# Gated graph recurrence, layer norms and a normalised graph convolution

A Trainium2 kernel in raw Bass, and a series of changes to it. Each change is traced through the code, then its result is given.

Each round takes `CH` = 4 chains of two graphs through `L` = 5 gated recurrent updates, so a round has `STEPS` = 20 slots `k`; the second half, a layer norm and a graph convolution with its residual sum, runs for the previous round in the same slots. The body is traced for round -1 (`START`), round 0 (`FIRST`), a loop of steady rounds, round `ROUNDS - 1` (`LAST_ROUND`) and round `ROUNDS` (`END`), and the plans say in which slot each chain's extra work falls. PE does transposes and matmuls into eight PSUM banks, ACT does high halves, gates and norms, DVE does low halves, statistics and gate arithmetic, Pool does `roots`, some low halves, small sums and `zh`, and sp moves data. Semaphores alone order the engines: `q.wait(s, per_round, count)` waits for `r * per_round + count`, and emits nothing when `count` is not above the last one recorded in `seen` for that semaphore in that round.

## The inputs

The reference program's inputs, by name, type and shape:

~~~text
x: float32 [32, 256, 128]
adj: float32 [32, 256, 256]
nodemask: float32 [32, 256]
L0_gnn_weight: float32 [5, 128, 128]
L0_gnn_w_ih: float32 [384, 128]
L0_gnn_w_hh: float32 [384, 128]
L0_gnn_b_ih: float32 [384]
L0_gnn_b_hh: float32 [384]
L1_gnn_weight: float32 [128, 128]
L1_gnn_bias: float32 [128]
~~~

## The kernel

This version passes the check below.

~~~python
import concourse.bass as bass
from concourse import mybir
from contextlib import ExitStack
def build(nc, x, adj, nodemask, w_msg, w_ih, w_hh, b_ih, b_hh, w_conv, b_conv, out):
    F32 = mybir.dt.float32
    F32R = mybir.dt.float32r
    ALU = mybir.AluOpType
    ACT = mybir.ActivationFunctionType
    AX = mybir.AxisListType
    B, N, D = x.shape
    L = w_msg.shape[0]
    P = 128
    K = N // P
    GB = 2
    T = GB * K
    COLS = T * P
    CH = 4
    ROUNDS = B // (GB * CH)
    STEPS = L * CH
    LAST = (L - 1) * CH
    ALL = STEPS * ROUNDS
    EPS = 1e-5
    NQ = 3
    x_v = x.rearrange("b n d -> (b n) d").rearrange("(g t p) d -> g p t d", t=T, p=P)
    out_v = out.rearrange("b n d -> (b n) d").rearrange("(g t p) d -> g p t d", t=T, p=P)
    adj_v = adj.rearrange("b n j -> (b n) j").rearrange("(g t p) j -> g p t j", t=T, p=P)
    ctx = ExitStack()
    with ctx:
        def sb(name, shape, dt=F32):
            return ctx.enter_context(nc.sbuf_tensor(name, shape, dt))
        def per_chain(name, shape, dt=F32, n=CH):
            return [sb(f"{name}{i}", shape, dt) for i in range(n)]
        def bank(name):
            return ctx.enter_context(nc.psum_tensor(name, [P, COLS], F32))
        def sem(name):
            return ctx.enter_context(nc.semaphore(name))
        ident = sb("ident", [P, P])
        minus_half = sb("minus_half", [P, 2 * T])
        eps = sb("eps", [P, 2 * T])
        zero = sb("zero", [P, T])
        w_conv_f = sb("w_conv_f", [P, P])
        n_mask_rows = B * K
        small_rows = sb("small_rows", [n_mask_rows + 2 * NQ, P])
        small_cols = sb("small_cols", [P, n_mask_rows + 2 * NQ])
        mask_cols = small_cols[:, 0:n_mask_rows]
        b_ih_cols = small_cols[:, n_mask_rows:n_mask_rows + NQ]
        b_hh_cols = small_cols[:, n_mask_rows + NQ:n_mask_rows + 2 * NQ]
        b_rz = sb("b_rz", [P, 2])
        b_out = sb("b_out", [P, T, P])
        u_hi = sb("u_hi", [P, L, NQ * P], F32R)
        u_lo = sb("u_lo", [P, L, NQ * P], F32R)
        v_hi = sb("v_hi", [P, NQ * P], F32R)
        v_lo = sb("v_lo", [P, NQ * P], F32R)
        c_hi = sb("c_hi", [P, P], F32R)
        c_lo = sb("c_lo", [P, P], F32R)
        h = per_chain("h", [P, COLS])
        h_hi = per_chain("h_hi", [P, COLS], F32R)
        h_lo = per_chain("h_lo", [P, COLS], F32R)
        h_end_all = sb("h_end_all", [P, CH * COLS])
        h_end = [h_end_all[:, c * COLS:(c + 1) * COLS] for c in range(CH)]
        n_hi = per_chain("n_hi", [P, T, P], F32R)
        n_lo = per_chain("n_lo", [P, T, P], F32R)
        edge = per_chain("edge", [P, T, N], F32R)
        h0 = per_chain("h0", [P, T, P])
        adj_a = per_chain("adj_a", [P, T, N], n=2)
        adj_b = per_chain("adj_b", [P, T, N])
        x2 = per_chain("x2", [P, T, P])
        h2_all = sb("h2_all", [P, 2 * COLS])
        h2 = [h2_all[:, i * COLS:(i + 1) * COLS].rearrange("p (t d) -> p t d", t=T) for i in range(2)]
        h2_hi = per_chain("h2_hi", [P, T, P], F32R)
        h2_lo = per_chain("h2_lo", [P, T, P], F32R)
        at_hi = per_chain("at_hi", [P, GB, K, N], F32R)
        at_lo = per_chain("at_lo", [P, GB, K, N], F32R)
        g_hi, g_lo = ([a[c][:, 0, :, :].rearrange("p k n -> p (k n)") for c in range(CH)] for a in (at_hi, at_lo))
        W3 = NQ * P
        w_ih_rows = h_end_all[:, 0:W3].rearrange("p (q e) -> p q e", q=NQ)
        w_hh_rows = h_end_all[:, W3:2 * W3].rearrange("p (q e) -> p q e", q=NQ)
        w_ih_t = h_end_all[:, 2 * W3:3 * W3]
        w_msg_rows = h_end_all[:, 3 * W3:3 * W3 + L * P].rearrange("p (l e) -> p l e", l=L)
        w_msg_t = h2_all[:, 0:L * P]
        p_hi = per_chain("p_hi", [P, COLS], F32R, n=2)
        p_lo = per_chain("p_lo", [P, COLS], F32R, n=2)
        r_g = per_chain("r_g", [P, COLS], n=2)
        z_g = per_chain("z_g", [P, COLS], n=2)
        cand = per_chain("cand", [P, COLS], n=2)
        zh = per_chain("zh", [P, COLS], n=2)
        st1 = per_chain("st1", [P, T, 6])
        st2 = per_chain("st2", [P, T, 6])
        mv1 = per_chain("mv1", [P, 2, T])
        mv2 = per_chain("mv2", [P, 3, T])
        spare = sb("spare", [P, 1])
        inv1 = per_chain("inv1", [P, T])
        inv2 = per_chain("inv2", [P, 2 * T])
        shift1 = per_chain("shift1", [P, T])
        shift2 = per_chain("shift2", [P, T])
        ps_hn = [bank("ps_hn0"), bank("ps_hn1")]
        ps_r, ps_z, ps_in, ps_p, ps_t, ps_x = (bank(n) for n in ("ps_r", "ps_z", "ps_in", "ps_p", "ps_t", "ps_x"))
        in_x1 = [sem(f"in_x1_{c}") for c in range(CH)]
        in_a1 = [sem(f"in_a1_{c}") for c in range(CH)]
        in_x2 = [sem(f"in_x2_{c}") for c in range(CH)]
        in_a2 = [sem(f"in_a2_{c}") for c in range(CH)]
        stored = [sem(f"stored_{c}") for c in range(CH)]
        in_w, in_msg, in_small, in_bias = sem("in_w"), sem("in_msg"), sem("in_small"), sem("in_bias")
        t_ready, p_ready, r_ready, z_ready, gates_ready = (
            sem(n) for n in ("t_ready", "p_ready", "r_ready", "z_ready", "gates_ready"))
        hend_t, adj_t, g_ready, y_ready = (sem(n) for n in ("hend_t", "adj_t", "g_ready", "y_ready"))
        t_hi, p_split_hi, r_done, z_done, n_done = (
            sem(n) for n in ("t_hi", "p_split_hi", "r_done", "z_done", "n_done"))
        h_hi_done = sem("h_hi_done")
        n_hi_first = sem("n_hi_first")
        h0_done, ln2_done, adj_summed = sem("h0_done"), sem("ln2_done"), sem("adj_summed")
        h2_hi_done, at_hi_done, g_hi_done, y_done = (
            sem(n) for n in ("h2_hi_done", "at_hi_done", "g_hi_done", "y_done"))
        t_lo, p_split_lo, rhn_done, cand_done, zn_done, h_done = (
            sem(n) for n in ("t_lo", "p_split_lo", "rhn_done", "cand_done", "zn_done", "h_done"))
        st1_done, mv1_done, edge_done = (
            sem(n) for n in ("st1_done", "mv1_done", "edge_done"))
        x2_done, st2_done, mv2_done, h2_done, at_lo_done, g_lo_done = (
            sem(n) for n in ("x2_done", "st2_done", "mv2_done", "h2_done", "at_lo_done", "g_lo_done"))
        zh_done = sem("zh_done")
        h_lo_done = sem("h_lo_done")
        h_first, n_lo_first, ve1_done, inv1_done, ve2_done, inv2_done, x3_done, h2_lo_done, out_done = (
            sem(n) for n in ("h_first", "n_lo_first", "ve1_done", "inv1_done", "ve2_done", "inv2_done",
                             "x3_done", "h2_lo_done", "out_done"))
        mi1_done, shift1_done, mi2_done, shift2_done = (
            sem(n) for n in ("mi1_done", "shift1_done", "mi2_done", "shift2_done"))
        ident0, ident_done, const_done = sem("ident0"), sem("ident_done"), sem("const_done")
        wt_ready, wt_act, wt_dve, u_ready, u_hi_done, u_lo_done = (
            sem(n) for n in ("wt_ready", "wt_act", "wt_dve", "u_ready", "u_hi_done", "u_lo_done"))
        def slots(at, d):
            out = {}
            for c, k in enumerate(at):
                out.setdefault(k, []).append((c, d))
            return out
        def joined(*parts):
            out = {}
            for part in parts:
                for k, work in part.items():
                    out.setdefault(k, []).extend(work)
            return out
        CONV = {k: [(p[0], int(p[1]), int(p[2]), -1)] for k, p in enumerate(
            "h00 a00 h10 a01 h20 a10 h30 a11 a20 a21 a30 a31 g00 g10 y00 g20 y10 g30 y20 y30".split())}
        def products(text):
            out = {}
            for word in text.split():
                k, p = word.split(":")
                out.setdefault(int(k), []).append((p[0], int(p[1]), int(p[2]), 0 if p.endswith("'") else -1))
            return out
        CONV_LAST_MID = products("1:a00 2:a10 3:a11 4:a21 5:a30 9:g10 11:g20 13:g30 "
                                 "14:a00' 15:a01' 16:a11' 17:a21' 18:a31'")
        CONV_LAST = products("0:h00 1:a01 2:h10 3:a20 4:h20 5:a31 6:h30 7:g00 11:y00 12:y10 13:y20 14:y30 "
                             "15:a10' 16:a20' 17:a30' 18:h00' 19:h10'")
        CONV_END = products("0:h20 1:h30 2:g00 3:g10 4:y00 5:g20 6:y10 7:g30 8:y20 9:y30")
        STEADY = dict(
            conv=CONV, conv_mid={}, banks=[ps_x],
            sum_adj=slots([0, 1, 2, 4], -1), stats2=slots([2, 4, 6, 8], -1), norm2=slots([3, 5, 7, 9], -1),
            scale2=slots([5, 7, 9, 11], -1), split2=slots([6, 8, 10, 12], -1), bias=slots([5, 7, 9, 11], -1),
            stats1=slots([12, 14, 15, 17], 1), norm1=slots([13, 15, 16, 18], 1), edges=slots([16, 17, 18, 19], 1))
        START = dict(STEADY, **{name: {17: [(0, 1), (1, 1)]} for name in ("stats1", "norm1", "edges")})
        FIRST = dict(STEADY, stats1=joined(STEADY["stats1"], {0: [(2, 0)], 1: [(3, 0)]}),
                     norm1=joined(STEADY["norm1"], {0: [(2, 0)], 1: [(3, 0)]}),
                     edges=joined(STEADY["edges"], {0: [(2, 0)], 1: [(3, 0)]}))
        LAST_ROUND = dict(STEADY, conv=CONV_LAST, conv_mid=CONV_LAST_MID,
                          sum_adj=joined(STEADY["sum_adj"], slots([12, 13, 15, 16], 0)),
                          stats2=joined(STEADY["stats2"], {19: [(0, 0)]}))
        END = dict(STEADY, conv=CONV_END, banks=[ps_x, ps_r, ps_z, ps_in], sum_adj={},
                   stats2={0: [(1, -1)], 1: [(2, -1)], 2: [(3, -1)]}, norm2=slots([0, 1, 2, 3], -1),
                   scale2=slots([0, 1, 2, 3], -1), split2=slots([1, 2, 3, 4], -1), bias=slots([1, 2, 3, 4], -1))
        class Round:
            def __init__(self, eng, r, first=None, last=None):
                self.eng, self.r = eng, r
                self.least, self.most = (r, r) if first is None else (first, last)
                self.base, self.counts, self.seen = {}, {}, {}
                self.end = self.least == ROUNDS
                self.plan = {-1: START, 0: FIRST, ROUNDS - 1: LAST_ROUND, ROUNDS: END}.get(self.least, STEADY)
                self.products = [p for k in range(STEPS)
                                 for p in self.work("conv_mid", k) + self.work("conv", k)]
            def work(self, name, k):
                return [w for w in self.plan[name].get(k, []) if self.group(w[-1])]
            def bank(self, product):
                banks = self.plan["banks"]
                return banks[self.products.index(product) % len(banks)]
            def before(self, product):
                i = self.products.index(product) - len(self.plan["banks"])
                return self.products[i] if i >= 0 else None
            def step(self, k):
                return 0 <= self.least * STEPS + k and self.most * STEPS + k < ALL
            def group(self, d):
                return 0 <= self.least + d and self.most + d < ROUNDS
            def value(self, per_round, count):
                if isinstance(self.r, int):
                    return self.r * per_round + count
                assert self.least * per_round + count > 0, (per_round, count)
                if per_round not in self.base:
                    self.base[per_round] = self.eng.snap(self.r * per_round)
                key = per_round, count
                if key not in self.counts:
                    self.counts = {key: self.eng.snap(self.base[per_round] + count)}
                return self.counts[key]
            def wait(self, s, per_round, count):
                if self.most * per_round + count > 0 and count > self.seen.get(id(s), (s, count - 1))[1]:
                    self.seen[id(s)] = s, count
                    self.eng.wait_ge(s, self.value(per_round, count))
        def y_scaled(q, c):
            return r_g[c % 2][:].rearrange("p (t d) -> p t d", t=T) if q.end else h2[c % 2]
        def rounds(eng, body):
            body(Round(eng, -1))
            body(Round(eng, 0))
            with eng.Fori(1, ROUNDS - 1) as r:
                body(Round(eng, r, 1, ROUNDS - 2))
            body(Round(eng, ROUNDS - 1))
            body(Round(eng, ROUNDS))
        block = ctx.enter_context(nc.Block())
        @block.sync
        def _(sp):
            sp.dma_start(small_rows[0:n_mask_rows, :],
                         nodemask.rearrange("b (k p) -> (b k) p", p=P)).then_inc(in_small, 16)
            sp.dma_start(small_rows[n_mask_rows:n_mask_rows + NQ, :],
                         b_ih.rearrange("(q p) -> q p", p=P)).then_inc(in_small, 16)
            sp.dma_start(small_rows[n_mask_rows + NQ:n_mask_rows + 2 * NQ, :],
                         b_hh.rearrange("(q p) -> q p", p=P)).then_inc(in_small, 16)
            sp.dma_start(w_ih_rows, w_ih.rearrange("(q p) e -> p q e", p=P)).then_inc(in_w, 16)
            sp.dma_start(w_hh_rows, w_hh.rearrange("(q p) e -> p q e", p=P)).then_inc(in_w, 16)
            sp.dma_start(w_msg_rows, w_msg.rearrange("l d e -> d l e")).then_inc(in_msg, 16)
            def body(q):
                r = q.r
                if q.group(+1):
                    for c in range(CH):
                        q.wait(h_first, CH, c + 1)
                        sp.dma_start(h0[c][:], x_v[(r + 1) * CH + c]).then_inc(in_x1[c], 16)
                    for c in range(2):
                        q.wait(edge_done, CH, CH + c - 1)
                        sp.dma_start(adj_a[c][:], adj_v[(r + 1) * CH + c]).then_inc(in_a1[c], 16)
                if q.least == -1:
                    sp.dma_start(w_conv_f[:], w_conv).then_inc(in_bias, 16)
                    for t in range(T):
                        sp.dma_start(b_out[:, t, :],
                                     b_conv.rearrange("(o d) -> o d", o=1).broadcast_to((P, P))).then_inc(in_bias, 16)
                if q.group(0):
                    for c in range(CH):
                        q.wait(at_lo_done, GB * CH, -GB * CH + GB * (c + 1))
                        sp.dma_start(adj_b[c][:], adj_v[r * CH + c]).then_inc(in_a2[c], 16)
                if q.group(+1):
                    for c in range(2, CH):
                        q.wait(edge_done, CH, CH + c - 1)
                        sp.dma_start(adj_a[c - 2][:], adj_v[(r + 1) * CH + c]).then_inc(in_a1[c], 16)
                for c in range(CH + 1):
                    if q.group(-1) and c < CH:
                        q.wait(out_done, CH, -CH + c + 1)
                        sp.dma_start(out_v[(r - 1) * CH + c], x2[c][:]).then_inc(stored[c], 16)
                    if q.group(0) and c > 0:
                        q.wait(stored[c - 1], 16, 0)
                        sp.dma_start(x2[c - 1][:], x_v[r * CH + c - 1]).then_inc(in_x2[c - 1], 16)
            rounds(sp, body)
            for c in range(CH):
                sp.wait_ge(stored[c], 16 * ROUNDS)
        @block.tensor
        def _(pe):
            pe.wait_ge(ident_done, 1)
            pe.wait_ge(in_w, 32)
            for i in range(NQ):
                nc.tensor.transpose(ps_r[:, i * P:(i + 1) * P], w_ih_rows[:, i, :], ident[:])
            for i in range(NQ):
                last = nc.tensor.transpose(ps_z[:, i * P:(i + 1) * P], w_hh_rows[:, i, :], ident[:])
            last.then_inc(wt_ready, 1)
            pe.wait_ge(in_msg, 16)
            for l in range(L):
                ps = ps_in if l < 4 else ps_p
                last = nc.tensor.transpose(ps[:, l % 4 * P:(l % 4 + 1) * P], w_msg_rows[:, l, :], ident[:])
            last.then_inc(wt_ready, 1)
            pe.wait_ge(in_small, 48)
            n = n_mask_rows + 2 * NQ
            nc.tensor.transpose(ps_t[:, 0:n], small_rows[:], ident[0:n, 0:n]).then_inc(wt_ready, 1)
            pe.wait_ge(wt_act, 2)
            pe.wait_ge(wt_dve, 1)
            for l in range(L):
                if l >= 2:
                    pe.wait_ge(u_lo_done, l - 1)
                nc.tensor.matmul(ps_hn[l % 2][:, 0:NQ * P], w_msg_t[:, l * P:(l + 1) * P], w_ih_t,
                                 start=True, stop=True).then_inc(u_ready, 1)
            def mm3(o, w_hi, w_lo, m_hi, m_lo, start, stop):
                nc.tensor.matmul(o, w_hi, m_hi, start=start, stop=False)
                nc.tensor.matmul(o, w_hi, m_lo, start=False, stop=False)
                return nc.tensor.matmul(o, w_lo, m_hi, start=False, stop=stop)
            def gate_h(o, i, c, stop):
                w = slice(i * P, (i + 1) * P)
                return mm3(o[:], v_hi[:, w], v_lo[:, w], h_hi[c][:], h_lo[c][:], True, stop)
            def gate_m(o, i, l, k, start):
                w = slice(i * P, (i + 1) * P)
                return mm3(o[:], u_hi[:, l, w], u_lo[:, l, w], p_hi[k % 2][:], p_lo[k % 2][:], start, True)
            def hn_and_r(q, k):
                l, c = k // CH, k % CH
                if l:
                    q.wait(h_hi_done, LAST, k - CH + 1)
                    q.wait(h_lo_done, LAST, k - CH + 1)
                else:
                    q.wait(t_hi, STEPS, k + 1)
                    q.wait(t_lo, STEPS, k + 1)
                q.wait(rhn_done, STEPS, k - 1)
                gate_h(ps_hn[k % 2], 2, c, True)
                q.wait(r_done, STEPS, k)
                gate_h(ps_r, 0, c, False)
                q.wait(p_split_hi, STEPS, k + 1)
                q.wait(p_split_lo, STEPS, k + 1)
                gate_m(ps_r, 0, l, k, False).then_inc(r_ready, 1)
            def z_and_in(q, k):
                l, c = k // CH, k % CH
                q.wait(z_done, STEPS, k)
                gate_h(ps_z, 1, c, False)
                gate_m(ps_z, 1, l, k, False).then_inc(z_ready, 1)
                q.wait(cand_done, STEPS, k)
                gate_m(ps_in, 2, l, k, True).then_inc(gates_ready, 1)
            def aggregate(q, k):
                c = k % CH
                if k % STEPS < CH:
                    e = k // STEPS * CH + c + 1
                    q.wait(n_hi_first, CH, e)
                    q.wait(n_lo_first, CH, e)
                    q.wait(edge_done, CH, e)
                else:
                    q.wait(t_hi, STEPS, k + 1)
                    q.wait(t_lo, STEPS, k + 1)
                q.wait(p_split_hi, STEPS, k)
                q.wait(p_split_lo, STEPS, k)
                for b in range(GB):
                    for i in range(K):
                        t = b * K + i
                        o = ps_p[:, b * N:(b + 1) * N]
                        nc.tensor.matmul(o, n_hi[c][:, t, :], edge[c][:, t, :], start=(i == 0), stop=False)
                        last = nc.tensor.matmul(o, n_lo[c][:, t, :], edge[c][:, t, :],
                                                start=False, stop=(i == K - 1))
                last.then_inc(p_ready, 1)
            def transposes(q, k):
                c = k % CH
                if k % STEPS < CH:
                    q.wait(h0_done, CH, k // STEPS * CH + c + 1)
                else:
                    q.wait(h_done, STEPS, k - CH + 1)
                q.wait(t_hi, STEPS, k)
                q.wait(t_lo, STEPS, k)
                for t in range(T):
                    src = h0[c][:, t, :] if k % STEPS < CH else h[c][:, t * P:(t + 1) * P]
                    last = nc.tensor.transpose(ps_t[:, t * P:(t + 1) * P], src, ident[:])
                last.then_inc(t_ready, 1)
            def has_left(q, product):
                kind, c, b, d = product
                if kind == "h":
                    q.wait(x2_done, CH, CH * d + c + 1)
                elif kind == "a":
                    q.wait(at_hi_done, GB * CH, GB * (CH * d + c) + b + 1)
                    q.wait(at_lo_done, GB * CH, GB * (CH * d + c) + b + 1)
                elif kind == "g":
                    q.wait(g_hi_done, CH, CH * d + c + 1)
                    q.wait(g_lo_done, CH, CH * d + c + 1)
                else:
                    q.wait(y_done, CH, CH * d + c + 1)
            def second_conv(q, product):
                kind, c, b, d = product
                if q.before(product):
                    has_left(q, q.before(product))
                elif q.end:
                    q.wait(x2_done, CH, 2 - CH)
                    q.wait(z_done, STEPS, 0)
                    q.wait(cand_done, STEPS, 0)
                else:
                    q.wait(t_hi, STEPS, 2)
                ps = q.bank(product)
                if kind == "h":
                    q.wait(h_done, STEPS, STEPS * d + LAST + c + 1)
                    for t in range(T):
                        last = nc.tensor.transpose(ps[:, t * P:(t + 1) * P],
                                                   h_end[c][:, t * P:(t + 1) * P], ident[:])
                    last.then_inc(hend_t, 1)
                elif kind == "a":
                    q.wait(in_a2[c], 16, 16 * (d + 1))
                    for i in range(K):
                        for n in range(K):
                            last = nc.tensor.transpose(
                                ps[:, i * N + n * P:i * N + (n + 1) * P],
                                adj_b[c][:, b * K + n, i * P:(i + 1) * P], ident[:])
                    last.then_inc(adj_t, 1)
                elif kind == "g":
                    q.wait(h2_hi_done, CH, CH * d + c + 1)
                    q.wait(h2_lo_done, CH, CH * d + c + 1)
                    q.wait(at_hi_done, GB * CH, GB * (CH * d + c + 1))
                    q.wait(at_lo_done, GB * CH, GB * (CH * d + c + 1))
                    for b in range(GB):
                        for i in range(K):
                            last = mm3(ps[:, b * N:(b + 1) * N],
                                       h2_hi[c][:, b * K + i, :], h2_lo[c][:, b * K + i, :],
                                       at_hi[c][:, b, i, :], at_lo[c][:, b, i, :], i == 0, i == K - 1)
                    last.then_inc(g_ready, 1)
                else:
                    q.wait(g_hi_done, CH, CH * d + c + 1)
                    q.wait(g_lo_done, CH, CH * d + c + 1)
                    for t in range(T):
                        w = slice(t * P, (t + 1) * P)
                        last = mm3(ps[:, w], g_hi[c][:, w], g_lo[c][:, w], c_hi[:], c_lo[:], True, True)
                    last.then_inc(y_ready, 1)
            pe.wait_ge(u_hi_done, L)
            pe.wait_ge(u_lo_done, L)
            pe.wait_ge(wt_act, 3)
            pe.wait_ge(wt_dve, 5)
            def body(q):
                for k in range(STEPS):
                    if q.step(k):
                        hn_and_r(q, k)
                    if q.step(k + 1):
                        aggregate(q, k + 1)
                    for product in q.work("conv_mid", k):
                        second_conv(q, product)
                    if q.step(k):
                        z_and_in(q, k)
                    for product in q.work("conv", k):
                        second_conv(q, product)
                    if q.step(k + 2):
                        transposes(q, k + 2)
            rounds(pe, body)
        @block.scalar
        def _(act):
            act.wait_ge(wt_ready, 1)
            nc.scalar.activation(v_hi[:], ps_z[:, 0:NQ * P], ACT.Copy).then_inc(wt_act, 1)
            act.wait_ge(wt_ready, 2)
            nc.scalar.activation(w_msg_t[:, 0:COLS], ps_in[:], ACT.Copy)
            nc.scalar.activation(w_msg_t[:, COLS:L * P], ps_p[:, 0:L * P - COLS], ACT.Copy).then_inc(wt_act, 1)
            for l in range(L):
                act.wait_ge(u_ready, l + 1)
                nc.scalar.activation(u_hi[:, l, :], ps_hn[l % 2][:, 0:NQ * P], ACT.Copy).then_inc(u_hi_done, 1)
            act.wait_ge(in_bias, 16 * (1 + T))
            nc.scalar.activation(c_hi[:], w_conv_f[:], ACT.Copy).then_inc(wt_act, 1)
            act.wait_ge(wt_dve, 4)
            def hi(dst, src):
                return nc.scalar.activation(dst, src, ACT.Copy)
            def leave(q, product):
                kind, c, b, d = product
                ps = q.bank(product)
                if kind == "a":
                    q.wait(adj_summed, CH, CH * d + c + 1)
                    q.wait(adj_t, GB * CH, GB * (CH * d + c) + b + 1)
                    hi(at_hi[c][:, b, :, :].rearrange("p k n -> p (k n)"), ps[:]).then_inc(at_hi_done, 1)
                elif kind == "g":
                    q.wait(g_ready, CH, CH * d + c + 1)
                    hi(g_hi[c], ps[:]).then_inc(g_hi_done, 1)
                elif kind == "y":
                    q.wait(y_ready, CH, CH * d + c + 1)
                    q.wait(h2_lo_done, CH, CH * d + min(c + 3, CH))
                    if c >= 2:
                        q.wait(out_done, CH, CH * d + c - 1)
                    for t in range(T):
                        last = nc.scalar.activation(y_scaled(q, c)[:, t, :], ps[:, t * P:(t + 1) * P], ACT.Copy,
                                                    scale=inv2[c][:, T + t:T + t + 1])
                    last.then_inc(y_done, 1)
            def sum_adj(q, c, d):
                q.wait(in_a2[c], 16, 16 * (d + 1))
                for t in range(T):
                    last = nc.scalar.activation(at_hi[c][:, t // K, t % K, :], adj_b[c][:, t, :],
                                                ACT.Copy, accum_out=mv2[c][:, 2, t:t + 1])
                last.then_inc(adj_summed, 1)
            def norm(dst, src, inv, shift):
                for t in range(T):
                    last = nc.scalar.activation(dst[:, t, :], src[:, t, :], ACT.Relu,
                                                bias=shift[:, t:t + 1], scale=inv[:, t:t + 1])
                return last
            def body(q):
                for k in range(STEPS):
                    c_next = (k + 1) % CH
                    if q.step(k + 1):
                        q.wait(t_ready, STEPS, k + 2)
                        if (k + 1) % STEPS < CH:
                            q.wait(gates_ready, STEPS, k + 2 - CH)
                            hi(h_hi[c_next][:], ps_t[:]).then_inc(t_hi, 1)
                        else:
                            q.wait(p_ready, STEPS, k + 2 - CH)
                            hi(n_hi[c_next][:].rearrange("p t d -> p (t d)"), ps_t[:]).then_inc(t_hi, 1)
                    if q.step(k - 1):
                        q.wait(cand_done, STEPS, k)
                        nc.scalar.activation(cand[(k - 1) % 2][:], cand[(k - 1) % 2][:], ACT.Tanh,
                                             bias=b_ih_cols[:, 2:3]).then_inc(n_done, 1)
                    if q.step(k):
                        q.wait(r_ready, STEPS, k + 1)
                        q.wait(rhn_done, STEPS, k - 1)
                        nc.scalar.activation(r_g[k % 2][:], ps_r[:], ACT.Sigmoid,
                                             bias=b_rz[:, 0:1]).then_inc(r_done, 1)
                    for product in q.work("conv", k - 1):
                        leave(q, product)
                    if q.step(k + 1):
                        q.wait(p_ready, STEPS, k + 2)
                        q.wait(gates_ready, STEPS, k)
                        hi(p_hi[(k + 1) % 2][:], ps_p[:]).then_inc(p_split_hi, 1)
                    if q.step(k - 1) and (k - 1) % STEPS < LAST:
                        q.wait(h_done, STEPS, k)
                        q.wait(gates_ready, STEPS, k)
                        hi(h_hi[(k - 1) % CH][:], h[(k - 1) % CH][:]).then_inc(h_hi_done, 1)
                    for product in q.work("conv_mid", k):
                        leave(q, product)
                    for c, d in q.work("norm1", k):
                        q.wait(shift1_done, CH, CH * d + c + 1)
                        norm(h0[c], h0[c], inv1[c], shift1[c]).then_inc(h0_done, 1)
                    if q.step(k + 2) and (k + 2) % STEPS < CH:
                        c = (k + 2) % CH
                        q.wait(h0_done, CH, (k + 2) // STEPS * CH + c + 1)
                        q.wait(p_ready, STEPS, k + 3 - CH)
                        hi(n_hi[c][:], h0[c][:]).then_inc(n_hi_first, 1)
                    for c, d in q.work("norm2", k):
                        q.wait(shift2_done, CH, CH * d + c + 1)
                        q.wait(x2_done, CH, CH * d + c + 1)
                        if c >= 2:
                            q.wait(h2_lo_done, CH, CH * d + c - 1)
                        norm(h2[c % 2], x2[c], inv2[c], shift2[c]).then_inc(ln2_done, 1)
                    for c, d in q.work("sum_adj", k):
                        sum_adj(q, c, d)
                    for c, d in q.work("split2", k):
                        q.wait(h2_done, CH, CH * d + c + 1)
                        hi(h2_hi[c][:], h2[c % 2]).then_inc(h2_hi_done, 1)
                    if q.step(k):
                        q.wait(z_ready, STEPS, k + 1)
                        q.wait(zn_done, STEPS, k - 1)
                        q.wait(zh_done, STEPS, k - 1)
                        nc.scalar.activation(z_g[k % 2][:], ps_z[:], ACT.Sigmoid,
                                             bias=b_rz[:, 1:2]).then_inc(z_done, 1)
                for product in q.work("conv", STEPS - 1):
                    leave(q, product)
            rounds(act, body)
        @block.vector
        def _(dve):
            dve.wait_ge(wt_ready, 1)
            nc.vector.tensor_copy(w_ih_t, ps_r[:, 0:NQ * P]).then_inc(wt_dve, 1)
            dve.wait_ge(wt_act, 1)
            nc.vector.tensor_tensor(v_lo[:], ps_z[:, 0:NQ * P], v_hi[:].bitcast(F32),
                                    ALU.subtract).then_inc(wt_dve, 1)
            dve.wait_ge(wt_ready, 3)
            nc.vector.tensor_copy(small_cols[:], ps_t[:, 0:n_mask_rows + 2 * NQ]).then_inc(wt_dve, 1)
            dve.wait_ge(wt_dve, 3)
            nc.vector.tensor_tensor(b_rz[:], b_ih_cols[:, 0:2], b_hh_cols[:, 0:2], ALU.add).then_inc(wt_dve, 1)
            for l in range(L):
                dve.wait_ge(u_hi_done, l + 1)
                nc.vector.tensor_tensor(u_lo[:, l, :], ps_hn[l % 2][:, 0:NQ * P], u_hi[:, l, :].bitcast(F32),
                                        ALU.subtract).then_inc(u_lo_done, 1)
            dve.wait_ge(wt_act, 3)
            nc.vector.tensor_tensor(c_lo[:], w_conv_f[:], c_hi[:].bitcast(F32), ALU.subtract).then_inc(wt_dve, 1)
            def lo(dst, src, part):
                return nc.vector.tensor_tensor(dst, src, part.bitcast(F32), ALU.subtract)
            def statistics(q, src, st, mv, st_done, mv_done, count):
                for t in range(T):
                    last = nc.vector.bn_stats(st[:, t, :], src[:, t, :])
                last.then_inc(st_done, 1)
                q.wait(st_done, CH, count)
                nc.vector.memset(spare[:], 0.0)
                for t in range(T):
                    last = nc.vector.bn_aggr(mv[:, 0:2, t], st[:, t, :])
                last.then_inc(mv_done, 1)
            def leave(q, product):
                kind, c, b, d = product
                ps = q.bank(product)
                if kind == "h":
                    q.wait(hend_t, CH, CH * d + c + 1)
                    q.wait(in_x2[c], 16, 16 * (d + 1))
                    for t in range(T):
                        col = ((q.r + d) * CH + c) * T + t
                        last = nc.vector.scalar_tensor_tensor(
                            x2[c][:, t, :], ps[:, t * P:(t + 1) * P], mask_cols[:, bass.ds(col, 1)],
                            x2[c][:, t, :], ALU.mult, ALU.add)
                    last.then_inc(x2_done, 1)
                elif kind == "a":
                    q.wait(at_hi_done, GB * CH, GB * (CH * d + c) + b + 1)
                    lo(at_lo[c][:, b, :, :].rearrange("p k n -> p (k n)"), ps[:],
                       at_hi[c][:, b, :, :].rearrange("p k n -> p (k n)")).then_inc(at_lo_done, 1)
                elif kind == "g":
                    q.wait(g_hi_done, CH, CH * d + c + 1)
                    lo(g_lo[c], ps[:], g_hi[c]).then_inc(g_lo_done, 1)
            def extras(q, k):
                for c, d in q.work("edges", k):
                    q.wait(in_a1[c], 16, 16 * (d + 1))
                    q.wait(p_ready, STEPS, STEPS * (d - 1) + LAST + c + 1)
                    nc.vector.tensor_scalar(edge[c][:], adj_a[c % 2][:], 0.0, None,
                                            ALU.not_equal).then_inc(edge_done, 1)
                for c, d in q.work("stats1", k):
                    q.wait(in_x1[c], 16, 16 * (d + 1))
                    statistics(q, h0[c], st1[c], mv1[c], st1_done, mv1_done, CH * d + c + 1)
                for c, d in q.work("stats2", k):
                    q.wait(x2_done, CH, CH * d + c + 1)
                    statistics(q, x2[c], st2[c], mv2[c], st2_done, mv2_done, CH * d + c + 1)
                for c, d in q.work("scale2", k):
                    q.wait(ln2_done, CH, CH * d + c + 1)
                    nc.vector.tensor_tensor(h2[c % 2], h2[c % 2],
                                            inv2[c][:, T:2 * T].unsqueeze(2).broadcast_to((P, T, P)),
                                            ALU.mult).then_inc(h2_done, 1)
            def body(q):
                for k in range(STEPS):
                    c_next, c_last = (k + 1) % CH, (k - 1) % CH
                    if q.least < 0:
                        extras(q, k)
                    if q.step(k + 1):
                        q.wait(t_hi, STEPS, k + 2)
                        if (k + 1) % STEPS < CH:
                            lo(h_lo[c_next][:], ps_t[:], h_hi[c_next][:]).then_inc(t_lo, 1)
                        else:
                            lo(n_lo[c_next][:].rearrange("p t d -> p (t d)"), ps_t[:],
                               n_hi[c_next][:].rearrange("p t d -> p (t d)")).then_inc(t_lo, 1)
                    if q.step(k - 1):
                        i = (k - 1) % 2
                        q.wait(n_done, STEPS, k)
                        nc.vector.scalar_tensor_tensor(cand[i][:], z_g[i][:], 1.0, cand[i][:],
                                                       ALU.subtract, ALU.mult).then_inc(zn_done, 1)
                        q.wait(zn_done, STEPS, k)
                        q.wait(zh_done, STEPS, k)
                        dst = h[c_last] if (k - 1) % STEPS < LAST else h_end[c_last]
                        nc.vector.tensor_tensor(dst[:], zh[i][:], cand[i][:], ALU.subtract).then_inc(h_done, 1)
                    if q.step(k):
                        q.wait(r_done, STEPS, k + 1)
                        nc.vector.scalar_tensor_tensor(cand[k % 2][:], ps_hn[k % 2][:], b_hh_cols[:, 2:3],
                                                       r_g[k % 2][:], ALU.add, ALU.mult).then_inc(rhn_done, 1)
                    for product in q.work("conv", k - 1):
                        leave(q, product)
                    if q.step(k + 1):
                        q.wait(p_split_hi, STEPS, k + 2)
                        lo(p_lo[(k + 1) % 2][:], ps_p[:], p_hi[(k + 1) % 2][:]).then_inc(p_split_lo, 1)
                    for product in q.work("conv_mid", k):
                        leave(q, product)
                    if q.least >= 0:
                        extras(q, k)
                    if q.step(k):
                        q.wait(gates_ready, STEPS, k + 1)
                        q.wait(rhn_done, STEPS, k + 1)
                        nc.vector.tensor_tensor(cand[k % 2][:], ps_in[:], cand[k % 2][:],
                                                ALU.add).then_inc(cand_done, 1)
                for product in q.work("conv", STEPS - 1):
                    leave(q, product)
            rounds(dve, body)
        @block.gpsimd
        def _(pool):
            nc.gpsimd.memset(ident[:], 0.0).then_inc(ident0, 1)
            nc.gpsimd.memset(minus_half[:], -0.5).then_inc(const_done, 1)
            nc.gpsimd.memset(eps[:], EPS).then_inc(const_done, 1)
            nc.gpsimd.memset(zero[:], 0.0).then_inc(const_done, 1)
            pool.wait_ge(ident0, 1)
            nc.gpsimd.affine_select(out=ident[:], in_=ident[:], compare_op=ALU.not_equal, fill=1.0, base=0,
                                    pattern=[[-1, P]], channel_multiplier=1).then_inc(ident_done, 1)
            pool.wait_ge(const_done, 3)
            def roots(q, mv, inv, shift, n, added, rooted, timed, done, count):
                nc.gpsimd.tensor_tensor(inv[:], mv[:, 1:n, :].rearrange("p s t -> p (s t)"),
                                        eps[:, 0:(n - 1) * T], ALU.add).then_inc(added, 1)
                q.wait(added, CH, count)
                nc.gpsimd.tensor_tensor(inv[:], inv[:], minus_half[:, 0:(n - 1) * T], ALU.pow).then_inc(rooted, 1)
                q.wait(rooted, CH, count)
                nc.gpsimd.tensor_tensor(shift[:], mv[:, 0, :], inv[:, 0:T], ALU.mult).then_inc(timed, 1)
                q.wait(timed, CH, count)
                nc.gpsimd.tensor_tensor(shift[:], zero[:], shift[:], ALU.subtract).then_inc(done, 1)
            def store_ready(q, product):
                kind, c, b, d = product
                if kind == "y":
                    q.wait(y_done, CH, CH * d + c + 1)
                    q.wait(x3_done, CH, CH * d + c + 1)
                    nc.gpsimd.tensor_tensor(x2[c][:], x2[c][:], y_scaled(q, c), ALU.add).then_inc(out_done, 1)
            def body(q):
                for k in range(STEPS):
                    c_next, c_last = (k + 1) % CH, (k - 1) % CH
                    if q.step(k + 1) and (k + 1) % STEPS < CH:
                        q.wait(t_lo, STEPS, k + 2)
                        nc.gpsimd.tensor_tensor(h[c_next][:], h_hi[c_next][:].bitcast(F32),
                                                h_lo[c_next][:].bitcast(F32), ALU.add).then_inc(h_first, 1)
                    if q.step(k - 1) and (k - 1) % STEPS < LAST:
                        q.wait(h_hi_done, LAST, k)
                        nc.gpsimd.tensor_tensor(h_lo[c_last][:], h[c_last][:], h_hi[c_last][:].bitcast(F32),
                                                ALU.subtract).then_inc(h_lo_done, 1)
                    for c, d in q.work("stats1", k):
                        q.wait(mv1_done, CH, CH * d + c + 1)
                        roots(q, mv1[c], inv1[c], shift1[c], 2, ve1_done, inv1_done, mi1_done, shift1_done, CH * d + c + 1)
                    if q.step(k + 2) and (k + 2) % STEPS < CH:
                        c = (k + 2) % CH
                        q.wait(n_hi_first, CH, (k + 2) // STEPS * CH + c + 1)
                        nc.gpsimd.tensor_tensor(n_lo[c][:], h0[c][:], n_hi[c][:].bitcast(F32),
                                                ALU.subtract).then_inc(n_lo_first, 1)
                    for c, d in q.work("stats2", k):
                        q.wait(adj_summed, CH, CH * d + c + 1)
                        q.wait(mv2_done, CH, CH * d + c + 1)
                        roots(q, mv2[c], inv2[c], shift2[c], 3, ve2_done, inv2_done, mi2_done, shift2_done, CH * d + c + 1)
                    for c, d in q.work("bias", k):
                        q.wait(ln2_done, CH, CH * d + c + 1)
                        nc.gpsimd.tensor_tensor(x2[c][:], x2[c][:], b_out[:], ALU.add).then_inc(x3_done, 1)
                    for c, d in q.work("split2", k):
                        q.wait(h2_hi_done, CH, CH * d + c + 1)
                        nc.gpsimd.tensor_tensor(h2_lo[c][:], h2[c % 2], h2_hi[c][:].bitcast(F32),
                                                ALU.subtract).then_inc(h2_lo_done, 1)
                    for product in q.work("conv", k - 1):
                        store_ready(q, product)
                    if q.step(k):
                        q.wait(z_done, STEPS, k + 1)
                        if k < CH:
                            q.wait(h_first, CH, k + 1)
                        nc.gpsimd.tensor_tensor(zh[k % 2][:], z_g[k % 2][:], h[k % CH][:],
                                                ALU.mult).then_inc(zh_done, 1)
                for product in q.work("conv", STEPS - 1):
                    store_ready(q, product)
            rounds(pool, body)
_INS = ["x", "adj", "nodemask", "L0_gnn_weight", "L0_gnn_w_ih", "L0_gnn_w_hh", "L0_gnn_b_ih", "L0_gnn_b_hh",
        "L1_gnn_weight", "L1_gnn_bias"]
def kernel(**inputs):
    import numpy as _np
    import concourse.bacc as _bacc
    from concourse import mybir as _mybir
    from concourse.bass_utils import run_bass_kernel_spmd as _run
    nc = _bacc.Bacc("TRN2", target_bir_lowering=False, num_devices=1)
    arrays, args = {}, []
    for name in _INS:
        a = _np.ascontiguousarray(inputs[name])
        arrays[f"in_{name}"] = a
        args.append(nc.dram_tensor(f"in_{name}", a.shape, _mybir.dt.from_np(a.dtype), kind="ExternalInput").ap())
    shape = inputs["x"].shape
    out = nc.dram_tensor("out", shape, _mybir.dt.from_np(_np.dtype("float32")), kind="ExternalOutput").ap()
    build(nc, *args, out)
    return _run(nc, [arrays], core_ids=[0]).results[0]["out"]
~~~

## The check

Each version is built for the chip and then run in the instruction-level simulator with its race detector on. The run must end, and the outputs must be finite and agree with the reference within bounds. A version can fail by a data race (a PSUM bank conflict among them), a semaphore race, a deadlock, NaN or inf, wrong values, a read of memory that it has not written, or a refusal by the build. The simulator fills memory that was never written with NaN and refuses most reads of bytes that still belong to an earlier tile.

## Change 1, to the kernel above

~~~diff
--- before.py
+++ after.py
@@ -148,7 +148,7 @@
             return out
         CONV_LAST_MID = products("1:a00 2:a10 3:a11 4:a21 5:a30 9:g10 11:g20 13:g30 "
                                  "14:a00' 15:a01' 16:a11' 17:a21' 18:a31'")
-        CONV_LAST = products("0:h00 1:a01 2:h10 3:a20 4:h20 5:a31 6:h30 7:g00 11:y00 12:y10 13:y20 14:y30 "
+        CONV_LAST = products("0:h00 1:a01 2:h10 3:a20 4:h20 5:a31 6:h30 7:g00 9:y00 11:y10 13:y20 14:y30 "
                              "15:a10' 16:a20' 17:a30' 18:h00' 19:h10'")
         CONV_END = products("0:h20 1:h30 2:g00 3:g10 4:y00 5:g20 6:y10 7:g30 8:y20 9:y30")
         STEADY = dict(
@@ -671,6 +671,9 @@
                         q.wait(n_hi_first, CH, (k + 2) // STEPS * CH + c + 1)
                         nc.gpsimd.tensor_tensor(n_lo[c][:], h0[c][:], n_hi[c][:].bitcast(F32),
                                                 ALU.subtract).then_inc(n_lo_first, 1)
+                    for c, d in q.work("stats1", k):
+                        q.wait(mv1_done, CH, CH * d + c + 1)
+                        roots(q, mv1[c], inv1[c], shift1[c], 2, ve1_done, inv1_done, mi1_done, shift1_done, CH * d + c + 1)
                     for c, d in q.work("stats2", k):
                         q.wait(adj_summed, CH, CH * d + c + 1)
                         q.wait(mv2_done, CH, CH * d + c + 1)
~~~

The change moves y00 and y10 to slots 9 and 11 of CONV_LAST and adds a stats1 loop calling roots after the n_lo subtraction on the pool engine. Two things are to be checked: whether roots raises shift1_done once per chain and round, and whether the h2_lo_done count that the scalar leave awaits for y00 and y10 is reachable from work issued before that wait.

`START` holds `17: [(0, 1), (1, 1)]` for both `stats1` and `norm1`. At k = 17 Pool's first loop runs `roots` for chains 0 and 1, raising `shift1_done` to 1 and 2. `q.step(k + 2)` is false there (-20 + 19), so the added loop follows at once and runs `roots` on chain 0 again; its `mv1_done` count 5 is below the 6 in `seen`, so nothing waits. `shift1_done` rises twice per chain.

ACT's `norm` for chain 0 starts at `shift1_done` 1 and reads `inv1[0]` as its scale. After that signal Pool waits only on `mv1_done`, `ve1_done`, `inv1_done` and `mi1_done`, all raised by DVE or Pool. The repeated `ALU.add` therefore overwrites `inv1[0]` with variance plus eps, unordered against ACT's reads: a data race.

The second place fails too. In `LAST_ROUND` the leave of y00 at k = 10 awaits the round's third `h2_lo_done`, but chain 2's `h2_hi` copy comes later in ACT's slot 10, a circle. `START` runs first, so the race is met first.

Verdict: it fails with a data race.

Result: the version failed with a data race.

~~~text
RaceCondition: Single-core race (core 0)
WRITE(inv10) without proper synchronization with prior op READ(inv10) which is Activation instruction #10, but this WRITE is only synchronized with Activation instructions through #9.
Prior Instruction I-3539 : ACT Activation wait:S[shift1_done]>=1 out=[dt.float32@h00_set:[[512, 128], [1, 128]]] in=[dt.float32@h00_set:[[512, 128], [1, 128]], dt.float32@shift10_set:[[4, 128], [1, 1]], dt.float32@inv10_set:[[4, 128], [1, 1]], 0] func=ActivationFunctionType.Relu 
Current Instruction I-6509 :  PL TensorTensor out=[dt.float32@inv10_set:[[4, 128], [1, 4]]] in=[dt.float32@mv10_set+4:[[8, 128], [1, 4]], dt.float32@eps_set:[[8, 128], [1, 4]]] op=AluOpType.add  update:S[ve1_done]++1
~~~

## Change 2, to the kernel above

~~~diff
--- before.py
+++ after.py
@@ -148,7 +148,7 @@
             return out
         CONV_LAST_MID = products("1:a00 2:a10 3:a11 4:a21 5:a30 9:g10 11:g20 13:g30 "
                                  "14:a00' 15:a01' 16:a11' 17:a21' 18:a31'")
-        CONV_LAST = products("0:h00 1:a01 2:h10 3:a20 4:h20 5:a31 6:h30 7:g00 11:y00 12:y10 13:y20 14:y30 "
+        CONV_LAST = products("0:h00 1:a01 2:h10 3:a20 4:h20 5:a31 6:h30 7:g00 9:y00 11:y10 13:y20 14:y30 "
                              "15:a10' 16:a20' 17:a30' 18:h00' 19:h10'")
         CONV_END = products("0:h20 1:h30 2:g00 3:g10 4:y00 5:g20 6:y10 7:g30 8:y20 9:y30")
         STEADY = dict(
~~~

The change moves product y00 from slot 11 to slot 9 of CONV_LAST and y10 from slot 12 to slot 11. Two things are to be checked: whether PE finds g_hi, g_lo and a drained ps_x for each product in the new order, and whether the h2_lo_done count awaited by the scalar leave depends only on split2 work issued before that wait.

In `products`, y00 now follows g10, the `conv_mid` entry of slot 9, and y10 follows g20 of slot 11. `second_conv` calls `has_left` on each predecessor, so y00 waits for g10's `g_hi_done` and `g_lo_done`, which cover chain 0's, and g20 waits for y00's `y_done`. PE finds its operands and a drained `ps_x`.

ACT leaves slot 9's product at k = 10. For y00 it awaits `h2_lo_done` at CH * d + min(c + 3, CH) = -4 + 3, the third split of this round. `split2` has chains 0 and 1 in slots 6 and 8, so two have arrived; chain 2 is in slot 10.

On Pool, slot 10's `split2` stands behind `q.wait(h_hi_done, LAST, k)`, the round's tenth `h_hi` copy. Nine are done, and ACT issues the tenth at k = 10 below the leave. ACT's queue is in order, so ACT waits for Pool's third split and Pool for ACT's tenth copy. Chain 2's own `h2_hi` copy also lies behind that leave. Neither engine moves: deadlock.

Verdict: it deadlocks.

Result: the version deadlocked.

~~~text
DeadlockException: Deadlock detected!
simulate(): machine quiescent with 12 timeline(s) still parked — deadlock:
  Core 0: PL waits for ACT, ACT waits for PL.
  The program has branches, so an instruction said to be still to come may never run.
  Core 0: PL is stuck at I-7051 (TensorTensor, kernel.py:664): h_hi_done (Sem138) is 57 and must be >= 58. ACT I-4691 (Activation, kernel.py:433) would add 1, but comes 6 instructions after I-4683, where ACT is stuck; 6 more instructions would add to it.
  Core 0: ACT is stuck at I-4683 (Activation, kernel.py:450): h2_lo_done (Sem171) is 10 and must be >= 11. PL I-7053 (TensorTensor, kernel.py:683) would add 1, but comes 1 instruction after I-7051, where PL is stuck; 5 more instructions would add to it.
[cut]
~~~

## Change 3, to the kernel above

~~~diff
--- before.py
+++ after.py
@@ -156,10 +156,10 @@
             sum_adj=slots([0, 1, 2, 4], -1), stats2=slots([2, 4, 6, 8], -1), norm2=slots([3, 5, 7, 9], -1),
             scale2=slots([5, 7, 9, 11], -1), split2=slots([6, 8, 10, 12], -1), bias=slots([5, 7, 9, 11], -1),
             stats1=slots([12, 14, 15, 17], 1), norm1=slots([13, 15, 16, 18], 1), edges=slots([16, 17, 18, 19], 1))
-        START = dict(STEADY, **{name: {17: [(0, 1), (1, 1)]} for name in ("stats1", "norm1", "edges")})
+        START = dict(STEADY, stats1={18: [(0, 1), (1, 1)]}, norm1={18: [(0, 1), (1, 1)]}, edges={18: [(0, 1)]})
         FIRST = dict(STEADY, stats1=joined(STEADY["stats1"], {0: [(2, 0)], 1: [(3, 0)]}),
                      norm1=joined(STEADY["norm1"], {0: [(2, 0)], 1: [(3, 0)]}),
-                     edges=joined(STEADY["edges"], {0: [(2, 0)], 1: [(3, 0)]}))
+                     edges=joined(STEADY["edges"], {0: [(1, 0)], 1: [(2, 0)], 2: [(3, 0)]}))
         LAST_ROUND = dict(STEADY, conv=CONV_LAST, conv_mid=CONV_LAST_MID,
                           sum_adj=joined(STEADY["sum_adj"], slots([12, 13, 15, 16], 0)),
                           stats2=joined(STEADY["stats2"], {19: [(0, 0)]}))
~~~

The change moves START's stats1 and norm1 to slot 18, leaves only chain 0's edges there, and gives FIRST the edges of chains 1, 2 and 3 at slots 0, 1 and 2. Two things are to be checked: whether DVE can reach each edge[c] write before any wait that depends on the aggregate reading it, and whether h0_done for chains 0 and 1 precedes its first waiters.

Slot 18 of `START` writes `edge[0]`, so `edge_done` is 1 when round 0 begins, and `edge[1]` is now due in slot 0. In round 0 DVE calls `extras(q, k)` only after `q.wait(p_split_hi, STEPS, k + 2)` and the `p_lo` subtraction. At k = 0 the write of `edge[1]` thus stands behind `p_split_hi` 2.

ACT brings `p_split_hi` to 2 with the `p_hi[(k + 1) % 2]` copy of slot 0, behind `p_ready` 2. PE brings `p_ready` to 2 with `aggregate(q, 1)`, which first waits for `edge_done` at e = 0 + 1 + 1 = 2. Only DVE's write of `edge[1]` supplies that. DVE waits for ACT, ACT for PE, and PE for DVE, with all three counts at 1.

For `h0_done`, ACT's `norm1` in `START` slot 18 precedes the `n_hi` copy of the same slot, and it needs only loads, `stats1` and `roots`. PE waits for 1 in slot 18 and 2 in slot 19, so this place holds. The circle remains, and round 0 deadlocks in slot 0.

Verdict: it deadlocks.

Result: the version deadlocked.

~~~text
DeadlockException: Deadlock detected!
simulate(): machine quiescent with 65 timeline(s) still parked — deadlock:
  core 0 I-3561: parked on SemWait { wait: SyncWait { sync_type: semaphore, id: 125, ant_name: Some("p_ready"), wait_mode: sem_ge_imm, wait_value: Some(2), wait_reg: None }, receive_overhead_ns: 8 }
  core 0 I-3563: parked on DeviceAcquire { device: Engine { engine: Activation, component: WAIT_STAGE }, role: OTHER, parts: DeviceParts { mask: 65535, mode: 0 } }
  core 0 I-3564: parked on DeviceAcquire { device: Engine { engine: Activation, component: WAIT_STAGE }, role: OTHER, parts: DeviceParts { mask: 65535, mode: 0 } }
  core 0 I-3565: parked on DeviceAcquire { device: Engine { engine: Activation, component: WAIT_STAGE }, role: OTHER, parts: DeviceParts { mask: 65535, mode: 0 } }
[cut]
~~~

## Change 4, to the kernel above

~~~diff
--- before.py
+++ after.py
@@ -652,44 +652,52 @@
                     q.wait(y_done, CH, CH * d + c + 1)
                     q.wait(x3_done, CH, CH * d + c + 1)
                     nc.gpsimd.tensor_tensor(x2[c][:], x2[c][:], y_scaled(q, c), ALU.add).then_inc(out_done, 1)
+            def extras(q, k):
+                for c, d in q.work("stats1", k):
+                    q.wait(mv1_done, CH, CH * d + c + 1)
+                    roots(q, mv1[c], inv1[c], shift1[c], 2, ve1_done, inv1_done, mi1_done, shift1_done, CH * d + c + 1)
+                for c, d in q.work("stats2", k):
+                    q.wait(adj_summed, CH, CH * d + c + 1)
+                    q.wait(mv2_done, CH, CH * d + c + 1)
+                    roots(q, mv2[c], inv2[c], shift2[c], 3, ve2_done, inv2_done, mi2_done, shift2_done, CH * d + c + 1)
+                for c, d in q.work("bias", k):
+                    q.wait(ln2_done, CH, CH * d + c + 1)
+                    nc.gpsimd.tensor_tensor(x2[c][:], x2[c][:], b_out[:], ALU.add).then_inc(x3_done, 1)
+                for c, d in q.work("split2", k):
+                    q.wait(h2_hi_done, CH, CH * d + c + 1)
+                    nc.gpsimd.tensor_tensor(h2_lo[c][:], h2[c % 2], h2_hi[c][:].bitcast(F32),
+                                            ALU.subtract).then_inc(h2_lo_done, 1)
             def body(q):
+                busy = q.step(0)
                 for k in range(STEPS):
                     c_next, c_last = (k + 1) % CH, (k - 1) % CH
                     if q.step(k + 1) and (k + 1) % STEPS < CH:
                         q.wait(t_lo, STEPS, k + 2)
                         nc.gpsimd.tensor_tensor(h[c_next][:], h_hi[c_next][:].bitcast(F32),
                                                 h_lo[c_next][:].bitcast(F32), ALU.add).then_inc(h_first, 1)
+                    if busy and k > (2 if q.least == 0 else 0):
+                        extras(q, k - 1)
+                    for product in q.work("conv", k - 1):
+                        store_ready(q, product)
                     if q.step(k - 1) and (k - 1) % STEPS < LAST:
                         q.wait(h_hi_done, LAST, k)
                         nc.gpsimd.tensor_tensor(h_lo[c_last][:], h[c_last][:], h_hi[c_last][:].bitcast(F32),
                                                 ALU.subtract).then_inc(h_lo_done, 1)
-                    for c, d in q.work("stats1", k):
-                        q.wait(mv1_done, CH, CH * d + c + 1)
-                        roots(q, mv1[c], inv1[c], shift1[c], 2, ve1_done, inv1_done, mi1_done, shift1_done, CH * d + c + 1)
+                    if not busy or (q.least == 0 and k < 2):
+                        extras(q, k)
                     if q.step(k + 2) and (k + 2) % STEPS < CH:
                         c = (k + 2) % CH
                         q.wait(n_hi_first, CH, (k + 2) // STEPS * CH + c + 1)
                         nc.gpsimd.tensor_tensor(n_lo[c][:], h0[c][:], n_hi[c][:].bitcast(F32),
                                                 ALU.subtract).then_inc(n_lo_first, 1)
-                    for c, d in q.work("stats2", k):
-                        q.wait(adj_summed, CH, CH * d + c + 1)
-                        q.wait(mv2_done, CH, CH * d + c + 1)
-                        roots(q, mv2[c], inv2[c], shift2[c], 3, ve2_done, inv2_done, mi2_done, shift2_done, CH * d + c + 1)
-                    for c, d in q.work("bias", k):
-                        q.wait(ln2_done, CH, CH * d + c + 1)
-                        nc.gpsimd.tensor_tensor(x2[c][:], x2[c][:], b_out[:], ALU.add).then_inc(x3_done, 1)
-                    for c, d in q.work("split2", k):
-                        q.wait(h2_hi_done, CH, CH * d + c + 1)
-                        nc.gpsimd.tensor_tensor(h2_lo[c][:], h2[c % 2], h2_hi[c][:].bitcast(F32),
-                                                ALU.subtract).then_inc(h2_lo_done, 1)
-                    for product in q.work("conv", k - 1):
-                        store_ready(q, product)
                     if q.step(k):
                         q.wait(z_done, STEPS, k + 1)
                         if k < CH:
                             q.wait(h_first, CH, k + 1)
                         nc.gpsimd.tensor_tensor(zh[k % 2][:], z_g[k % 2][:], h[k % CH][:],
                                                 ALU.mult).then_inc(zh_done, 1)
+                if busy:
+                    extras(q, STEPS - 1)
                 for product in q.work("conv", STEPS - 1):
                     store_ready(q, product)
             rounds(pool, body)
~~~

The change gathers four pool loops into extras, run one slot later in busy rounds apart from round 0's first slots, and moves store_ready ahead of the h_lo subtraction. Two things are to be checked: whether every slot of extras is issued exactly once in each round, and whether scalar waits on shift1_done, shift2_done, h2_lo_done and out_done never depend on pool work queued behind later scalar work.

`busy` is false in `START` and `END`, where `extras(q, k)` runs all 20 slots undelayed. In later busy rounds k = 1 to 19 issue slots 0 to 18 and the tail issues 19. In round 0, k = 0 and 1 issue their own slots, k = 2 none, k = 3 to 19 issue 2 to 18, and the tail 19. Each slot runs once.

In busy rounds slot s, save 19 and round 0's 0 and 1, now runs early in Pool's slot s + 1, ahead of any `h_hi_done` wait, and its inputs come from ACT and DVE slots up to s. ACT asks no sooner: `stats1` 12, 14, 15, 17 meet `norm1` 13, 15, 16, 18, and `stats2` 2, 4, 6, 8 meet `norm2` 3, 5, 7, 9, where chains 2 and 3 also need `split2` 6 and 8.

In `LAST_ROUND` PE's g00, g10, g20 and g30 in slots 7, 9, 11 and 13 meet `split2` 6, 8, 10 and 12. The leaves of y00 and y10 at k = 12 and 13 need `split2` 10 and 12; those of y20 and y30 at 14 and 15 need stores Pool issues at 12 and 13. The moved `store_ready` awaits a `y_done` that ACT raises in the same slot above its `h_hi` and `n_hi` copies, which Pool's later waits need anyway. `END` finishes its extras in slot 4, before the first store at 5. No wait closes a circle.

Verdict: it passes the check.

Result: the version passed the check.
